# A change to a kernel

A Trainium2 kernel in raw Bass. Each change is traced through the code before it is run; then its result is given, and at the end why.

## The inputs

The reference program's inputs, by name, type and shape:

~~~text
x: float32 [32, 128, 128]
ctx_1024: float32 [32, 128, 128]
L0_xattn_Wg: float32 [128, 8]
L0_xattn_bg: float32 [8]
L0_xattn_W1: float32 [8, 128, 512]
L0_xattn_b1: float32 [8, 512]
L0_xattn_W2: float32 [8, 512, 128]
L0_xattn_b2: float32 [8, 128]
L0_ffn_Wg: float32 [16, 128]
L0_ffn_W1: float32 [16, 128, 128]
L0_ffn_b1: float32 [16, 128]
L0_ffn_W2: float32 [16, 128, 128]
L0_ffn_b2: float32 [16, 128]
L0_ffn_W3: float32 [16, 128, 128]
L0_ffn_b3: float32 [16, 128]
L1_xattn_Wq: float32 [128, 128]
L1_xattn_Wk: float32 [128, 128]
L1_xattn_Wv: float32 [128, 128]
L1_xattn_bv: float32 [128]
L1_xattn_Wo: float32 [128, 128]
L1_xattn_bo: float32 [128]
L1_ffn_ln_gamma: float32 [128]
L1_ffn_ln_beta: float32 [128]
L1_ffn_fc1_q: int32 [128, 512]
L1_ffn_fc1_scales: float32 [1, 512]
L1_ffn_fc1_bias: float32 [512]
L1_ffn_fc2_q: int32 [512, 128]
L1_ffn_fc2_scales: float32 [4, 128]
L1_ffn_fc2_bias: float32 [128]
~~~

## The kernel

This version passes the check below. Parts that the changes do not touch are left out, as marked.

~~~python
import numpy as np
import concourse.bass as bass
from concourse import mybir
from contextlib import ExitStack
F32 = mybir.dt.float32
F32R = mybir.dt.float32r
BF16 = mybir.dt.bfloat16
F16 = mybir.dt.float16
I32 = mybir.dt.int32
U32 = mybir.dt.uint32
ALU = mybir.AluOpType
ACT = mybir.ActivationFunctionType
AX = mybir.AxisListType.X
P = 128
NB = 8
BT = 512
NT = BT // P
TT = NB * NT
NH2 = 2
TH = TT // NH2
BH = NB // NH2
EPS = 1e-5
EA, FA = 8, 512
CA = FA // P
EB = 16
# ... lines 26 to 33 left out
RB = P + EB
NH, HD = 16, 8
HG = 4
SG = NH // HG
MASKED = -1e30
# ... lines 39 to 42 left out
def build(nc, x, ctxT, first, early, c_kv, c_ones, a_w1, a_b1, a_w2, b_w1, b_w3, b_last, b_w2, late, b_b2, c_w, d_fc1, d_fc2, d_scales, out):
    with ExitStack() as ctx:
        def sb(name, shape, dt=F32):
            return ctx.enter_context(nc.sbuf_tensor(name, shape, dt))
        def sem(name):
            return ctx.enter_context(nc.semaphore(name))
        hid_ps = [ctx.enter_context(nc.psum_tensor(f"hid_ps{k}", [P, BT], F32)) for k in range(4)]
        y_ps = [ctx.enter_context(nc.psum_tensor(f"y_ps{k}", [P, BT], F32)) for k in range(2)]
        cb_ps = ctx.enter_context(nc.psum_tensor("cb_ps", [P, BT], F32))
        tr_ps = ctx.enter_context(nc.psum_tensor("tr_ps", [P, BT], F32))
        xt_a = nc.dram_tensor("a_tokens", (TH * P, P), F32, kind="Internal").ap()
        xs_a = nc.dram_tensor("a_slots", (GA * BT, P), F32, kind="Internal").ap()
        ys_a = [nc.dram_tensor(f"a_rows{h}", (GA * BT, P), F32, kind="Internal").ap() for h in range(NH2)]
        xt_b = [nc.dram_tensor(f"b_tokens{h}", (TH * P, RB), F32, kind="Internal").ap() for h in range(NH2)]
        ys_b = [nc.dram_tensor(f"b_rows{h}", (GB * BT, P), F32, kind="Internal").ap() for h in range(NH2)]
        brow = nc.dram_tensor("bias_rows", (3, EA * P), BF16, kind="Internal").ap()
        k_half = nc.dram_tensor("k_halves", (2, NB * P, BT), F32, kind="Internal").ap()
        k_img = nc.dram_tensor("k_strips", (STEPS * P, BT), F32, kind="Internal").ap()
        v_img = nc.dram_tensor("v_rows", (NB * P, VW), F32, kind="Internal").ap()
        nought = nc.dram_tensor("nought", (P, NT * BT), F32, kind="Internal").ap()
        X = sb("X", [P, NB * BT])
# ... lines 64 to 74 left out
        zb = sb("zb", [P, 2, BT])
        sg = sb("sg", [P, 2, BT])
# ... lines 77 to 81 left out
        brows = sb("brows", [P, 8 * BT], BF16)
        rt = sb("rt", [P, 4 * TH * EB])
        ident = sb("ident", [P, P])
        ident16 = sb("ident16", [P, P], BF16)
        before16 = sb("before16", [P, P], BF16)
        ones16 = sb("ones16", [P, P], BF16)
        pick = sb("pick", [P, 3, P], BF16)
        pickcol = sb("pickcol", [P, 3])
        maskq = sb("maskq", [P, P], BF16)
        lower, upper = sb("lower", [P, EA, EA], BF16), sb("upper", [P, EA, EA], BF16)
        firsts = sb("firsts", [P, 2 * EA + GA * NT + 1])
        wga, bga, iot = firsts[:, 0:EA], firsts[:, EA:2 * EA], firsts[:, 2 * EA:]
# ... lines 94 to 96 left out
        reset = sb("reset", [P, TH * EB], BF16)
# ... lines 98 to 118 left out
        def spread(v, *dims):
            return bass.AP(v.tensor, v.offset, [list(v.ap[0])] + [list(d) for d in dims])
# ... lines 121 to 161 left out
        BIASW = EA * P // P
# ... lines 163 to 165 left out
        bias16 = zb[:, 1, 0:2 * BIASW].bitcast(BF16)[:, 0:3 * BIASW].rearrange("p (k w) -> p k w", k=3)
        gates = sb("gates", [P, NH2, 2, TH])
        gap = sb("gap", [P, NH2, TH])
        idx_a = sb("idx_a", [P, NH2, 2, TH], I32)
        idx_b = sb("idx_b", [P, NH2, 2, TH], I32)
        eid_a = sb("eid_a", [P, NH2, GA * NT], I32)
        eid_b = sb("eid_b", [P, NH2, GA * NT], I32)
        idx_sa = sb("idx_sa", [P, GA * NT], I32)
        idx_sb = sb("idx_sb", [P, NH2, GB * NT], I32)
        gsel = sb("gsel", [P, NH2, GB * NT, NG])
        w4 = sb("w4", [P, 3, NT, EG])
        wbs = spread(wide[:, 0, 0, P:P + EB], [RB, TH], [1, EB])
        small = sb("small", [P, 4, GA * NT])
        wtmp = small[:, 2:4].rearrange("p k n -> p (k n)")[:, 0:NT * EG * NG]
        mx8 = raw[:, 1, 0:8 * TH].rearrange("p (t k) -> p t k", t=TH)
        in_first, in_late = sem("in_first"), sem("in_late")
# ... lines 182 to 194 stand in the diff
        cleared = sem("cleared")
        filled_a = sem("filled_a")
        tab_a, tab_b = sem("tab_a"), [sem(f"tab_b{h}") for h in range(NH2)]
        hots, inv_mm, slots_ready = sem("hots"), sem("inv_mm"), sem("slots_ready")
        w_sel, row_a = sem("w_sel"), sem("row_a")
        var_s, rstd_s, xn_a, nb_ready = sem("var_s"), sem("rstd_s"), sem("xn_a"), sem("nb_ready")
# ... lines 201 to 266 left out
        def mm3(dst, wh, wl, xh, xl, start=True, stop=True):
# ... lines 268 to 270 left out
        class Chain:
# ... lines 272 to 276 left out
            def __call__(self, ins):
                ins.then_inc(dve, 1)
                self.n += 1
                self.eng.wait_ge(dve, self.base + self.n)
# ... lines 281 to 285 left out
        NRAW_A = len(raw_src)
        EQ = BT // P
        for src, wh, wl in ((b_w1, bw1h, bw1l), (b_w3, bw3h, bw3l)):
# ... lines 289 to 317 left out
        def tiles_of(q):
            return min(NT, SA - q % GA * NT) if q < QA else min(NT, SB - (q - QA) % GB * NT)
        def landed(q):
            if GA <= q < QA:
                return x_ld[q % 3], sum(16 for m in range(GA, q + 1) if m % 3 == q % 3)
            return x_got[q % 3], sum(16 * tiles_of(m) for m in range(q % 3, q + 1, 3) if not GA <= m < QA and m not in FIRST)
# ... lines 324 to 330 left out
        SPLIT_P = 4
        ctx2 = yg[:].rearrange("p r k v -> p (r k v)")
        HT = BH * BT
        block = ctx.enter_context(nc.Block())
        @block.sync
        def _(sp):
# ... lines 337 to 343 stand in the diff
                    sp.wait_ge(raw_lo[lo_engine(m)], lo_count(m))
                dst = raw_buf(k)[:, 0:raw_src[k][0].shape[1]]
                sp.dma_start(dst if k < NRAW_C else dst.bitcast(I32), raw_src[k][0]).then_inc(in_raw[raw_slot(k)], 16)
            def fill_a(g0, g1):
# ... lines 348 to 363 stand in the diff
            sp.wait_ge(cleared, 1)
            sp.dma_start(brows[6:9, 0:EA * P], brow).then_inc(bias_row, 16)
            sp.wait_ge(x_tile[2], 32)
            for b in range(BH, NB):
                sp.dma_start(X[:, b * BT:(b + 1) * BT].rearrange("p (t d) -> p t d", t=NT),
                             x[b * BT:(b + 1) * BT, :].rearrange("(t p) d -> p t d", p=P)).then_inc(in_x[BH], 16)
            sp.wait_ge(cleared, 2)
            for k in range(4):
                fill_a(k * GA // 4, (k + 1) * GA // 4)
            sp.dma_start(nought.rearrange("p (c d) -> p c d", d=BT), spread(sg[:, 1, :], [0, NT], [1, BT])).then_inc(filled_a, 16)
# ... lines 374 to 380 left out
            def load_ctx(i):
# ... lines 382 to 385 left out
                sp.dma_start(ctx2[:, u:u + BT], ctxT[:, b * BT:(b + 1) * BT]).then_inc(in_ctx[b % BH], 16)
# ... lines 387 to 393 left out
            def lay_k(i):
                b = KVB[i]
                sp.wait_ge(k_st[i % 2], 32 * (i // 2 + 1))
                for r in range(3):
                    dst = k_img[b * SG * P:(b + 1) * SG * P, :].rearrange("(n r) c -> n r c", r=4 * HD)
                    src = k_half[r // 2, b * P:(b + 1) * P, :].rearrange("(n r) c -> n r c", r=HD)
                    sp.dma_start(dst[:, r * HD:(r + 1) * HD, :], src).then_inc(k_done, 16)
# ... lines 401 to 411 left out
            def load_tail():
                sp.wait_ge(b_sum, NB - 1)
                sp.dma_start(scales[:], d_scales.rearrange("p (k n) -> p k n", k=2)).then_inc(in_aside, 16)
                load_raw(NRAW_C)
                load_raw(NRAW_C + 1)
# ... lines 417 to 420 left out
            def store_rows(q):
                if q < QA:
                    sp.wait_ge(a_y, 2 * q + 2)
                    h, g = divmod(q, GA)
                    dst = ys_a[h][g * BT:(g + 1) * BT, :]
                else:
                    sp.wait_ge(b_y, 2 * (q - QA) + 2)
                    h, g = divmod(q - QA, GB)
                    dst = ys_b[h][g * BT:(g + 1) * BT, :]
                sp.dma_start(dst.rearrange("(p j) d -> p (j d)", j=NT), yo[:, q % 2, :]).then_inc(y_st[q % 2], 16)
            sp.wait_ge(slots_ready, 1)
# ... lines 432 to 438 stand in the diff
            sp.dma_start(wkv, c_kv).then_inc(in_late, 16)
            for q in range(QA + QB):
# ... lines 441 to 499 left out
        def _(pool):
            g = nc.gpsimd
            n = 0
            def step(ins):
                nonlocal n
                ins.then_inc(const_step, 1)
                n += 1
                pool.wait_ge(const_step, n)
            g.memset(mhalf[:], -0.5)
            step(g.memset(ident[:], 0.0))
            step(g.affine_select(out=ident[:], in_=ident[:], compare_op=ALU.not_equal, fill=1.0, base=0,
                                 pattern=[[-1, P]], channel_multiplier=1))
            step(g.affine_select(out=less_last, in_=ident[:], compare_op=ALU.not_equal, fill=-1.0, base=1 - P,
                                 pattern=[[0, P]], channel_multiplier=1))
            g.memset(wide[:, :, :, P - 1:P], 1.0)
            step(g.memset(lower[:], 1.0))
            step(g.memset(upper[:], 1.0))
            step(g.affine_select(out=lower[:], in_=lower[:], compare_op=ALU.is_gt, fill=0.0, base=0,
                                 pattern=[[1, EA], [-1, EA]], channel_multiplier=0))
            step(g.affine_select(out=upper[:], in_=upper[:], compare_op=ALU.is_ge, fill=0.0, base=0,
                                 pattern=[[-1, EA], [1, EA]], channel_multiplier=0))
            g.memset(ones16[:], 1.0)
            step(g.memset(before16[:], 1.0))
# ... lines 523 to 535 stand in the diff
                g.tensor_tensor(rstds[:, t0:t0 + NT], vepss[:, t0:t0 + NT], mhalf[:, 0, :], ALU.pow).then_inc(rstd_s, 1)
            def split_low(k):
                _, wh, wl = raw_src[k]
                pool.wait_ge(raw_hi, k + 1)
                g.tensor_tensor(wl, raw_view(k), wh.bitcast(F32), ALU.subtract).then_inc(raw_lo[lo_engine(k)], 1)
            def scatter_a(b, lo=0, hi=2 * NT):
                i = b % BH
                if b == BH and lo == 0:
                    pool.wait_ge(idx_ready, 2)
                    pool.wait_ge(filled_a, 64)
                pool.wait_ge(xn_a, i + 1)
                for jk in range(lo, hi):
                    j, k = divmod(jk, 2)
# ... lines 549 to 556 stand in the diff
                    h = (q - QA) // GB
                    pool.wait_ge(slots_ready, h + 2)
                    pool.wait_ge(tab_b[h], 16)
                if q >= 3:
# ... lines 561 to 567 stand in the diff
                        h, gq = divmod(q - QA, GB)
                        src, rows, w = xt_b[h], idx_sb[:, h, gq * NT + j:gq * NT + j + 1], RB
                    g.indirect_dma_start(xr[:, q % 3, j * RB:j * RB + w], None, src,
                                         bass.IndirectOffsetOnAxis(ap=rows.bitcast(U32), axis=0)
                                         ).then_inc(x_tile[min(j, 2)] if q in FIRST else x_got[q % 3], 16)
# ... lines 573 to 589 left out
            def gather_b(b, lo=0, hi=2 * NT):
# ... lines 591 to 594 left out
                for jk in range(lo, hi):
# ... lines 596 to 600 left out
            def rows_b_landed(h):
                total = [0, 0]
                for q in range(QA + (h + 1) * GB):
# ... lines 604 to 617 stand in the diff
            gather_slots(4)
            gather_slots(5)
            power(6, 7)
# ... lines 621 to 623 left out
            gather_slots(6)
            scatter_a(5, 4, 8)
            gather_slots(7)
            scatter_a(6, 0, 4)
            gather_slots(8)
            scatter_a(6, 4, 8)
            gather_slots(9)
# ... lines 631 to 681 left out
            def mask_keys(s, b):
                pool.wait_ge(c_exp, NT * s + b + 1)
                g.affine_select(out=prob[b], in_=prob[b], compare_op=ALU.is_gt, fill=0.0, base=1,
                                pattern=[[0, HG], [P, P]], channel_multiplier=-(P + 1)).then_inc(c_mask, 1)
# ... lines 686 to 710 left out
        def ln_stats(eng, link, off):
# ... lines 712 to 719 left out
            nc.vector.scalar_tensor_tensor(veps[:, 1, :], veps[:, 0, :], EPS, mv[:, :, 1],
                                           op0=ALU.mult, op1=ALU.add).then_inc(var_ready, 1)
# ... lines 722 to 727 left out
        def _(eng):
# ... lines 729 to 732 left out
            def split_low(k):
                eng.wait_ge(raw_hi, k + 1)
                _, wh, wl = raw_src[k]
                v.tensor_tensor(wl, raw_view(k), wh.bitcast(F32), ALU.subtract).then_inc(raw_lo[lo_engine(k)], 1)
# ... lines 737 to 747 left out
            def tile_bases(E, tmpc):
# ... lines 749 to 752 left out
                tiles, base = (small[:, k, 0:E] for k in range(2))
# ... lines 754 to 757 left out
            def tile_experts(E, h, G, tmpc, eid):
                tiles, base, end, ef = (small[:, k, :] for k in range(4))
# ... lines 760 to 772 left out
            def place_rows(E, sel0, sel1, pp, tmpc, halves):
                excl, base = cb_ps[:, 0:TH * E], small[:, 1, :]
                posf, posi = slot_ints(tmpc)
                p0, p1 = (pp[:, k * TH * E:(k + 1) * TH * E].rearrange("p (t e) -> p t e", e=E) for k in range(2))
                link(v.scalar_tensor_tensor(p0, spread(base, [0, TH], [1, E]), float(P),
                                            excl.rearrange("p (t e) -> p t e", e=E), op0=ALU.mult, op1=ALU.add))
                link(v.tensor_tensor(p1, p0, sel1, ALU.mult))
                link(v.tensor_tensor(p0, p0, sel0, ALU.mult))
                link(v.tensor_reduce(posf, pp[:, 0:2 * TH * E].rearrange("p (t e) -> p t e", e=E), AX, ALU.add))
                link(v.tensor_copy(posi[:, 0], posf))
                if halves:
                    v.tensor_scalar(posi[:, 1], posi[:, 0], P - 1, None, ALU.bitwise_and)
                    link(v.tensor_scalar(posi[:, 2], posi[:, 0], 7, None, ALU.logical_shift_right))
                    v.tensor_copy(lohi16[:, 0:2 * TH], posi[:, 1])
                    link(v.tensor_copy(lohi16[:, 2 * TH:], posi[:, 2]))
# ... lines 788 to 795 left out
            def tile_hots(n, buf):
                hot = buf[:, 0:2 * TH * n].rearrange("p (k n) -> p k n", k=2 * TH)
                link(v.tensor_tensor(hot, spread(io16[:], [0, 2 * TH], [1, n]), spread(lohi16[:, 2 * TH:], [1, 2 * TH], [0, n]),
                                     ALU.is_equal))
                hot4 = buf[:, 0:2 * TH * n].rearrange("p (k t n) -> p k t n", k=2, t=TH)
                v.tensor_tensor(hot4, hot4, spread(id16[:], [0, 2], [1, TH], [0, n]), ALU.mult).then_inc(hots, 1)
            def row_hots(c, buf):
                v.tensor_tensor(buf.rearrange("p (k r) -> p k r", r=P), spread(io16[:], [0, TH], [1, P]),
                                spread(lohi16[:, c * TH:], [1, TH], [0, P]), ALU.is_equal).then_inc(hots, 1)
            def inverted(part, n, dst):
                eng.wait_ge(inv_mm, CH * (part + 1))
                v.tensor_copy(dst, cb_ps[:, 2 * P:2 * P + n]).then_inc(slots_ready, 1)
            lgas = [u.rearrange("p (t e) -> p t e", e=EA) for u in (rt[:, 0:TH * EA], sg[:, 0, 2 * TH * EA:3 * TH * EA])]
            mxa = rt[:, TH * EA:2 * TH * EA].rearrange("p (t e) -> p t e", e=EA)
            ixa = rt[:, 2 * TH * EA:3 * TH * EA].bitcast(U32).rearrange("p (t e) -> p t e", e=EA)
            ixf = rt[:, 3 * TH * EA:3 * TH * EA + 2 * TH].rearrange("p (k t) -> p k t", k=2)
            s0a, s1a = (rt[:, 3 * TH * EA + 2 * TH + k * TH * EA:3 * TH * EA + 2 * TH + (k + 1) * TH * EA]
                        .rearrange("p (t e) -> p t e", e=EA) for k in range(2))
# ... lines 814 to 823 stand in the diff
                    ins = v.max(mxa[:, t, :], lga[:, t, :])
                link(ins)
                v.tensor_tensor(gap[:, h], mxa[:, :, 1], mxa[:, :, 0], ALU.subtract).then_inc(exp_in, 1)
            def find_a(h):
                for t in range(TH):
                    ins = v.max_index(ixa[:, t, :], mxa[:, t, :], lgas[h][:, t, :])
                link(ins)
            def choose_a(h):
                v.tensor_copy(ixf[:, 0], ixa[:, :, 0])
                link(v.tensor_copy(ixf[:, 1], ixa[:, :, 1]))
                v.tensor_tensor(s0a, spread(iotan, [0, TH], [1, EA]), spread(ixf[:, 0], [1, TH], [0, EA]), ALU.is_equal)
                link(v.tensor_tensor(s1a, spread(iotan, [0, TH], [1, EA]), spread(ixf[:, 1], [1, TH], [0, EA]), ALU.is_equal))
                if h:
                    eng.wait_ge(counted, h)
                v.tensor_tensor(m16[:].rearrange("p (t e) -> p t e", e=EA), s0a, s1a, ALU.add).then_inc(chosen, 1)
# ... lines 839 to 843 left out
            def stats(b):
                t0 = (b % BH) * NT
                for t in range(NT):
                    ins = v.bn_stats(st[:, t, :], X[:, b * BT + t * P:b * BT + (t + 1) * P])
                link(ins)
                v.memset(carry[:], 0.0)
                for t in range(NT):
                    ins = v.bn_aggr(mvs[:, t0 + t, :], st[:, t, :])
                link(ins)
                v.tensor_scalar_add(vepss[:, t0:t0 + NT], mvs[:, t0:t0 + NT, 1], EPS).then_inc(var_s, 1)
            def apply_rows(b, dst, pitch):
                for t in range(NT):
                    tt = (b % BH) * NT + t
                    ins = v.tensor_scalar(dst[:, t * pitch:t * pitch + P - 1], X[:, b * BT + t * P:b * BT + (t + 1) * P - 1],
                                          mvs[:, tt, 0:1], rstds[:, tt:tt + 1], ALU.subtract, ALU.mult)
                return ins
            def apply_a(b):
                i = b % BH
                eng.wait_ge(rstd_s, b + 1)
                eng.wait_ge(tab_a, 16 * BH)
                apply_rows(b, wide[:, i].rearrange("p t d -> p (t d)"), RB).then_inc(xn_a, 1)
            def shifts(b, n=1):
                t0 = (b % BH) * NT
# ... lines 867 to 876 stand in the diff
            link(v.tensor_copy(bias16[:, 1], biasq[:, 0]))
# ... lines 878 to 909 stand in the diff
            def combine_a(b, k):
                h, i = divmod(b, BH)
                if k == 0:
                    eng.wait_ge(y_ld[b % 2], 16 * 2 * NT * (b // 2 + 1))
                for j in range(NT):
                    t = i * NT + j
                    xs = X[:, b * BT + j * P:b * BT + (j + 1) * P]
                    ins = v.scalar_tensor_tensor(xs, yg[:, b % 2, k, j * P:(j + 1) * P], gates[:, h, k, t:t + 1], xs,
                                                 op0=ALU.mult, op1=ALU.add)
                ins.then_inc(a_sum, 1)
                eng.wait_ge(a_sum, 2 * b + k + 1)
            def combine_b(b):
                eng.wait_ge(y_ld[b % 2], 16 * 2 * NT * (NB // 2 + b // 2 + 1))
                xs = X[:, b * BT:(b + 1) * BT]
                link(v.tensor_tensor(xs, xs, yg[:, b % 2, 0], ALU.add))
                v.tensor_tensor(xs, xs, yg[:, b % 2, 1], ALU.add).then_inc(b_sum, 1)
# ... lines 926 to 976 left out
            def add_b2(b):
                eng.wait_ge(b2_done, b + 1)
                xs = X[:, b * BT:(b + 1) * BT]
                v.tensor_tensor(xs, xs, cb_ps[:], ALU.add).then_inc(b2_sum, 1)
                eng.wait_ge(b2_sum, b + 1)
            def x_low_first(q, k):
                eng.wait_ge(s_xh, slots_done(q, k))
                js = slice(PIECES[k][0] * P, PIECES[k][1] * P)
                v.tensor_tensor(xTl[:, q % 2, js], tr_ps[:, js], xTh[:, q % 2, js].bitcast(F32), ALU.subtract).then_inc(s_xl, 1)
                if q >= QA:
# ... lines 987 to 993 left out
                    v.tensor_reduce(w4[:, q % 3, j0:j1, :].rearrange("p j e -> p (j e)"),
                                    wtmp[:, j0 * n:j1 * n].rearrange("p (n g) -> p n g", g=NG), AX, ALU.add).then_inc(w_sel, 1)
                    eng.wait_ge(w_sel, weights_done(q, k))
            def x_low(q):
# ... lines 998 to 1003 left out
                v.tensor_tensor(xTl[:, q % 2, :], tr_ps[:], xTh[:, q % 2, :].bitcast(F32), ALU.subtract).then_inc(s_xl, 1)
# ... lines 1005 to 1059 left out
            for n in range(NA):
# ... lines 1061 to 1075 left out
                for i in range(NB):
# ... lines 1077 to 1079 left out
                    if n == VAT[i] + 1:
# ... lines 1081 to 1083 left out
                        dst = v_out.rearrange("p (n d) -> p n d", d=HD + 1)[:, :, 0:HD]
# ... lines 1085 to 1189 left out
            def normalise(s):
# ... lines 1191 to 1195 left out
                dst = spread(att[:, (s // SG) % 2, (s % SG) * HG * HD:], [P, NT], [HD, HG], [1, HD])
# ... lines 1197 to 1212 left out
            for tau in range(-3, STEPS + 3):
# ... lines 1214 to 1244 left out
                if tau % SG == 2:
                    b = (tau + 6) // SG
                    if 1 <= b < NB:
                        eng.wait_ge(xTh_ready, C0 + b + 1)
                        v.tensor_tensor(xTl[:, b % 2, :], tr_ps[:], xTh[:, b % 2, :].bitcast(F32),
                                        ALU.subtract).then_inc(xTl_ready, 1)
# ... lines 1251 to 1253 left out
                if tau % SG == 3:
                    b = (tau - 7) // SG
                    if 0 <= b < NB - 1:
                        eng.wait_ge(back_done, C0 + b + 2)
                        xs = X[:, b * BT:(b + 1) * BT]
                        v.tensor_tensor(xs, xs, tr_ps[:], ALU.add).then_inc(x_updated, 1)
                        eng.wait_ge(x_updated, C0 + b + 2)
                    b = (tau + 5) // SG
                    if 0 <= b < NB:
                        eng.wait_ge(c_qh, b + 1)
                        v.tensor_tensor(headl, y_ps[1][:], headh.bitcast(F32), ALU.subtract).then_inc(c_ql, 1)
                if tau == 24:
                    eng.wait_ge(in_aside, 32)
                    for k in (NRAW_C, NRAW_C + 1):
                        eng.wait_ge(in_raw[raw_slot(k)], raw_landed(k))
                        slot = raw[:, k % 2, :]
                        v.scalar_tensor_tensor(slot, slot.bitcast(I32), -128.0, scales[:, k - NRAW_C, :],
                                               op0=ALU.add, op1=ALU.mult).then_inc(c_folds, 1)
                if tau == 25:
# ... lines 1273 to 1276 left out
                    v.tensor_tensor(b1d[:], b1d[:], cb_ps[:, 0:CD], ALU.add).then_inc(c_folds, 1)
# ... lines 1278 to 1286 left out
            def low_x(b):
                eng.wait_ge(xTh_ready, NB + b + 1)
                v.tensor_tensor(xTl[:, b % 2, :], tr_ps[:], xTh[:, b % 2, :].bitcast(F32), ALU.subtract).then_inc(xTl_ready, 1)
# ... lines 1290 to 1296 left out
            def low_d(b, c):
                eng.wait_ge(d_hh, CD * b + c + 1)
                v.tensor_tensor(dl[:, c, :], dhf[:, c % 2, :], dh[:, c, :].bitcast(F32), ALU.subtract).then_inc(d_hl, 1)
            def write_back(b):
                eng.wait_ge(back_done, NB + 2 + b)
                xs = X[:, (b % NB) * BT:(b % NB + 1) * BT]
                v.tensor_tensor(xs, xs, cb_ps[:], ALU.add).then_inc(x_updated, 1)
# ... lines 1304 to 1321 left out
        def _(eng):
# ... lines 1323 to 1328 left out
            def exps(h):
                eng.wait_ge(exp_in, h + 1)
                a.activation(gap[:, h], gap[:, h], ACT.Exp).then_inc(exp_done, 1)
            def load_x(b):
                a.dma_start(X[:, b * BT:(b + 1) * BT].rearrange("p (t d) -> p t d", t=NT),
                            x[b * BT:(b + 1) * BT, :].rearrange("(t p) d -> p t d", p=P)).then_inc(in_x[min(b, BH)], 16)
            def normal_rows(b, lo, hi, w):
                i = b % BH
                for t in range(lo, hi):
# ... lines 1338 to 1347 left out
            def unfold(k):
                eng.wait_ge(fold_mm, k + 1)
                a.activation(fold_buf(k)[0:P - 1, :], hid_ps[k % 4][0:P - 1, :], ACT.Copy).then_inc(folded, 1)
                eng.wait_ge(folded, k + 1)
# ... lines 1352 to 1366 stand in the diff
                if q >= 2 and k == 0:
                    if q - 1 <= QA:
                        eng.wait_ge(a_up, (first_a + [NA])[q - 1])
                    else:
                        eng.wait_ge(b_up, first_b[q - 1 - QA])
                js = slice(PIECES[k][0] * P, PIECES[k][1] * P)
                a.activation(xTh[:, q % 2, js], tr_ps[:, js], ACT.Copy).then_inc(s_xh, 1)
            def x_high(q):
# ... lines 1375 to 1380 left out
                a.activation(xTh[:, q % 2, :], tr_ps[:], ACT.Copy).then_inc(s_xh, 1)
            def relu(n):
# ... lines 1383 to 1385 left out
                a.activation(zb[:, n % 2, :], hid_ps[n % 2][:], ACT.Relu).then_inc(a_relu, 1)
# ... lines 1387 to 1392 left out
            def background(h, T):
                for i in range(BH):
# ... lines 1395 to 1409 left out
                    if T == LOG[h][i]:
                        eng.wait_ge(r_logits, b + 1)
                        a.activation(rt[:, i * NT * EB:(i + 1) * NT * EB], cb_ps[:, 0:NT * EB], ACT.Copy).then_inc(r_scores, 1)
                if T == SGM[h]:
                    eng.wait_ge(r_scores, BH * (h + 1))
                    a.activation(rt[:, 0:TH * EB], rt[:, 0:TH * EB], ACT.Sigmoid).then_inc(r_sgm, 1)
# ... lines 1416 to 1460 left out
            def gate(m):
# ... lines 1462 to 1464 left out
                a.activation(sg[:, m % 2, :], hid_ps[0][:], ACT.Silu).then_inc(b_sg, 1)
# ... lines 1466 to 1473 left out
            for m in range(NBT):
# ... lines 1475 to 1487 left out
                if T in B2A:
# ... lines 1489 to 1492 left out
                    a.activation(combT, cb_ps[0:EB, :], ACT.Copy).then_inc(b2_comb, 1)
# ... lines 1494 to 1497 left out
                elif T == 32:
                    eng.wait_ge(xT_done, C0 + 1)
                    a.activation(xTh[:, 0, :], tr_ps[:], ACT.Copy).then_inc(xTh_ready, 1)
# ... lines 1501 to 1511 left out
            for tau in range(-3, STEPS + 3):
# ... lines 1513 to 1520 left out
                if 0 <= tau - 1 < STEPS:
# ... lines 1522 to 1524 left out
                    a.activation(osb, y_ps[0][:], ACT.Copy).then_inc(c_osb, 1)
# ... lines 1526 to 1533 left out
                if tau % SG == 1:
                    b = (tau - 5) // SG
                    if 0 <= b < NB:
                        eng.wait_ge(c_ot, b + 1)
                        a.activation(ah, tr_ps[:], ACT.Copy).then_inc(c_ah, 1)
                if tau % SG == 2:
                    b = (tau + 6) // SG
                    if 1 <= b < NB:
                        eng.wait_ge(xT_done, C0 + b + 1)
                        a.activation(xTh[:, b % 2, :], tr_ps[:], ACT.Copy).then_inc(xTh_ready, 1)
                    b = (tau - 6) // SG
                    if 0 <= b < NB:
                        eng.wait_ge(c_wo, b + 1)
                        a.activation(accT[:, b % 2, :], y_ps[1][:], ACT.Identity, bias=bo[:, 0:1]).then_inc(acc_ready, 1)
# ... lines 1548 to 1551 left out
                if tau % SG == 3:
                    b = (tau + 5) // SG
                    if 0 <= b < NB:
                        eng.wait_ge(c_pq, b + 1)
                        a.activation(headh, y_ps[1][:], ACT.Copy).then_inc(c_qh, 1)
            def high_x(b):
                eng.wait_ge(xT_done, NB + b + 1)
                a.activation(xTh[:, b % 2, :], tr_ps[:], ACT.Copy).then_inc(xTh_ready, 1)
# ... lines 1560 to 1569 left out
            def halve(b):
                eng.wait_ge(d_down, CD * (b + 1))
                a.activation(accT[:, b % 2, :], y_ps[b % 2][:], ACT.Identity, bias=b2h[:, 0:1], scale=0.5).then_inc(acc_ready, 1)
# ... lines 1573 to 1584 left out
        def _(eng):
            t = nc.tensor
            eng.sem_inc(back_done, 1)
            def fwd():
                for k in range(NT):
                    ins = t.transpose(tr_ps[:, k * P:(k + 1) * P], xnt[:, k * P:(k + 1) * P], ident[:])
                ins.then_inc(xT_done, 1)
            def back(p):
# ... lines 1593 to 1600 stand in the diff
                        eng.wait_ge(in_ctx[BH], 16 * BH)
# ... lines 1602 to 1608 stand in the diff
                    t.matmul(cb_ps[:, c + s * E:c + TH * E], ones16[:], m16[:, 0:(TH - s) * E], start=False, stop=s == TH - 1)
                c += TH * E
                for s in range(TH):
                    ins = t.matmul(cb_ps[:, c:c + E], ones16[:], m16[:, s * E:(s + 1) * E], start=s == 0, stop=s == TH - 1)
                ins.then_inc(counted, 1)
            eng.wait_ge(in_first, 16)
            eng.wait_ge(consts, 1)
# ... lines 1616 to 1623 left out
            def fold(k):
                eng.wait_ge(in_raw[raw_slot(k)], raw_landed(k))
                if k >= 4:
# ... lines 1627 to 1641 stand in the diff
                t.load(regs[q % 3], eid[0:1, h, g * NT:(g + 1) * NT])
                return [t.snap(r, min_val=0, max_val=top) for r in regs[q % 3]]
            def slots_T_first(q, k):
# ... lines 1645 to 1648 left out
                for j in range(j0, j1):
                    ins = t.transpose(tr_ps[:, j * P:(j + 1) * P], xr[:, q % 3, j * RB:j * RB + P], ident[:])
# ... lines 1651 to 1680 left out
            def down_a(n):
# ... lines 1682 to 1690 left out
                t.matmul(y[:, c0:c0 + P], pick[:, 2, :], brows[:, bass.ds(e * P, P)], start=False, stop=True).then_inc(a_down, 1)
            def background(h, T):
                for i in range(BH):
                    b = h * BH + i
                    if T == FWD[h][i]:
# ... lines 1696 to 1698 left out
                        else:
                            eng.wait_ge(slots_ready, 1)
                            eng.wait_ge(idx_ready, NH2 + h)
# ... lines 1702 to 1704 left out
                        for k in range(NT):
                            ks = slice(k * P, (k + 1) * P)
                            ins = t.transpose(cb_ps[:, ks], wide[:, i, k, 0:P], ident[:])
                        ins.then_inc(r_fwd, 1)
                    if T == LOG[h][i]:
                        eng.wait_ge(r_xTf, b + 1)
                        for k in range(NT):
                            ins = t.matmul(cb_ps[:, k * EB:(k + 1) * EB], raw[:, 1, k * P:(k + 1) * P], wgb[:], start=True, stop=True)
                        ins.then_inc(r_logits, 1)
                if T == PRE[h]:
                    eng.wait_ge(chosen, NH2 + h + 1)
# ... lines 1716 to 1718 left out
                    if T == INV[h] + c // 2:
                        inverse(h + 1, c, GB * NT, yg[:, c // 2].rearrange("p k v -> p (k v)").bitcast(F16), rt[:].bitcast(F16))
# ... lines 1721 to 1727 stand in the diff
            up_a(1)
            slots_T_first(0, 2)
# ... lines 1730 to 1736 stand in the diff
                    down_a(n)
                if n + 2 < NA:
                    up_a(n + 2)
# ... lines 1740 to 1748 left out
                for i in range(NB):
                    b, u = KVB[i], i % 4 * BT
                    if n == KAT[i]:
                        if i >= 2:
                            eng.wait_ge(in_ctx[b % BH], 16 * (b // BH + 2))
# ... lines 1754 to 1758 left out
                        t.matmul(cb_ps[:], wkv[:, 0:P], ctx2[:, u:u + BT], start=True, stop=True).then_inc(kv_mm, 1)
# ... lines 1760 to 2080 left out
~~~

## The check

Each version is built for the chip and then run in the instruction-level simulator with its race detector on. The run must end, and the outputs must be finite and agree with the reference within bounds. A version can fail by a data race, a semaphore race, a deadlock, NaN or inf, wrong values, a read of memory that it has not written, or a refusal by the build. The simulator fills memory that was never written with NaN and refuses most reads of bytes that still belong to an earlier tile.

## Change 1, to the kernel above

~~~diff
--- before.py
+++ after.py
@@ -182,13 +182,14 @@
         in_ctx, in_x = [sem(f"in_ctx{k}") for k in range(BH + 1)], [sem(f"in_x{k}") for k in range(BH + 1)]
         in_raw = [sem(f"in_raw{k}") for k in range(4)]
         in_aside = sem("in_aside")
-        consts, const_step = sem("consts"), sem("const_step")
+        consts, picks, const_step = sem("consts"), sem("picks"), sem("const_step")
         raw_hi, raw_lo = sem("raw_hi"), [sem(f"raw_lo{k}") for k in range(2)]
         in_last, fold_mm, folded = sem("in_last"), sem("fold_mm"), sem("folded")
         b_folded = sem("b_folded")
         bias_row = sem("bias_row")
         biased = sem("biased")
         in_w2a, in_w2b = sem("in_w2a"), sem("in_w2b")
+        logits_part = sem("logits_part")
         logits_a, exp_in, exp_done = sem("logits_a"), sem("exp_in"), sem("exp_done")
         chosen, counted, idx_ready, eid_ready = sem("chosen"), sem("counted"), sem("idx_ready"), sem("eid_ready")
         dve = sem("dve")
@@ -337,7 +338,6 @@
             sp.dma_start(firsts[:], first).then_inc(in_first, 16)
             for b in range(BH):
                 sp.dma_start(X[:, HT + b * BT:HT + (b + 1) * BT], ctxT[:, b * BT:(b + 1) * BT]).then_inc(in_ctx[b], 16)
-            sp.dma_start(zb[:, 0, 0:BIASW + P], early).then_inc(in_aside, 16)
             def load_raw(k):
                 last = [m for m in range(k) if raw_slot(m) == raw_slot(k)][-1:] if k >= NRAW_A else []
                 for m in last:
@@ -348,16 +348,19 @@
                 src = spread(sg[:, 1, :], [0, (g1 - g0) * NT], [1, P])
                 rows = xs_a[g0 * BT:g1 * BT, :]
                 sp.dma_start(rows.rearrange("(p j) d -> p j d", p=P), src).then_inc(filled_a, 16)
-            for k in range(NRAW_A):
+            for k in range(2):
+                load_raw(k)
+            sp.dma_start(zb[:, 0, 0:BIASW + P], early).then_inc(in_aside, 16)
+            for k in range(2, NRAW_A):
                 load_raw(k)
             sp.dma_start(staged[P - 1:P, NRAW_A * BT:(NRAW_A + EA) * BT], a_b1).then_inc(in_last, 16)
+            for b in range(BH, NB):
+                c = (b - BH) * BT
+                sp.dma_start(ctx2[:, c:c + BT], ctxT[:, HT + c:HT + c + BT]).then_inc(in_ctx[BH], 16)
             sp.wait_ge(bias_row, 1)
             sp.dma_start(brow.rearrange("k (p j) -> p k j", p=P), bias16).then_inc(bias_row, 16)
             for e in range(0, EA, 2):
                 sp.dma_start(w2a[:, e * FA:(e + 2) * FA], a_w2[:, e * FA:(e + 2) * FA]).then_inc(in_w2a, 16)
-            for b in range(BH, NB):
-                c = (b - BH) * BT
-                sp.dma_start(ctx2[:, c:c + BT], ctxT[:, HT + c:HT + c + BT]).then_inc(in_ctx[BH], 16)
             sp.dma_start(lates[:], late).then_inc(in_late, 16)
             sp.dma_start(b2b[:], b_b2).then_inc(in_late, 16)
             sp.wait_ge(bias_row, 17)
@@ -432,7 +435,7 @@
             load_raw(NRAW_A)
             load_raw(NRAW_A + 1)
             sp.dma_start(w2b, b_w2).then_inc(in_w2b, 16)
-            sp.wait_ge(logits_a, NH2)
+            sp.wait_ge(logits_a, 1)
             for i in (2, 3):
                 load_ctx(i)
             sp.wait_ge(filled_a, 80)
@@ -523,13 +526,6 @@
             step(g.affine_select(out=before16[:], in_=before16[:], compare_op=ALU.is_gt, fill=0.0, base=0,
                                  pattern=[[1, P]], channel_multiplier=-1))
             g.memset(veps[:], 1.0).then_inc(consts, 1)
-            g.memset(brows[:].bitcast(F32), 0.0).then_inc(cleared, 1)
-            step(g.memset(reset[:], 1.0))
-            g.memset(reset[:].rearrange("p (t e) -> p t e", e=EB)[:, :, 0:1], 0.0)
-            step(g.memset(maskq[:], 0.0))
-            step(g.affine_select(out=maskq[:], in_=maskq[:], compare_op=ALU.is_gt, fill=MASKED, base=0,
-                                 pattern=[[-1, P]], channel_multiplier=1))
-            g.memset(maskq[0:1, 0:1], 0.0).then_inc(consts, 1)
             def power(b, count):
                 t0 = (b % BH) * NT
                 pool.wait_ge(var_s, count)
@@ -549,8 +545,8 @@
                     t = i * NT + j
                     g.indirect_dma_start(xs_a, bass.IndirectOffsetOnAxis(ap=idx_a[:, 1, k, t:t + 1].bitcast(U32), axis=0),
                                          wide[:, i, j, 0:P], None).then_inc(scat, 16)
-            def gather_slots(q):
-                if q == 0:
+            def gather_slots(q, lo=0, hi=NT):
+                if q == 0 and lo == 0:
                     pool.wait_ge(slots_ready, 1)
                     pool.wait_ge(tab_a, 16 * BH)
                 if q >= QA and (q - QA) % GB == 0:
@@ -561,7 +557,7 @@
                     pool.wait_ge(s_xT, groups_done(q - 3))
                 if q - 3 >= QA:
                     pool.wait_ge(w_sel, weights_done(q - 3))
-                for j in range(tiles_of(q)):
+                for j in range(lo, min(hi, tiles_of(q))):
                     if q < GA:
                         src, rows, w = xt_a, idx_sa[:, q * NT + j:q * NT + j + 1], P
                     else:
@@ -604,14 +600,25 @@
                     total[q % 2] += 16
                 for s in range(2):
                     pool.wait_ge(y_st[s], total[s])
-            g.memset(sg[:, 1, :], 0.0).then_inc(cleared, 1)
             power(0, 1)
             power(1, 2)
-            for k in range(SPLIT_P):
-                split_low(k)
             power(2, 3)
+            g.memset(brows[:].bitcast(F32), 0.0).then_inc(cleared, 1)
+            step(g.memset(reset[:], 1.0))
+            g.memset(reset[:].rearrange("p (t e) -> p t e", e=EB)[:, :, 0:1], 0.0)
+            step(g.memset(maskq[:], 0.0))
+            step(g.affine_select(out=maskq[:], in_=maskq[:], compare_op=ALU.is_gt, fill=MASKED, base=0,
+                                 pattern=[[-1, P]], channel_multiplier=1))
+            g.memset(maskq[0:1, 0:1], 0.0).then_inc(consts, 1)
+            g.memset(sg[:, 1, :], 0.0).then_inc(cleared, 1)
             power(3, 4)
-            for q in range(4):
+            split_low(0)
+            split_low(1)
+            gather_slots(0, 0, 2)
+            split_low(2)
+            split_low(3)
+            gather_slots(0, 2, NT)
+            for q in range(1, 4):
                 gather_slots(q)
             power(4, 5)
             power(5, 6)
@@ -814,10 +821,26 @@
             ppa = sg[:, 0, 0:2 * TH * EA]
             tmp0, tmpa = zb[:, 0, :], xnt[:]
             def biased_a(h):
-                eng.wait_ge(logits_a, h + 1)
+                eng.wait_ge(logits_a, h)
                 lgp = y_ps[h][:, 0:TH * EA].rearrange("p (t e) -> p t e", e=EA)
                 v.tensor_tensor(lgas[h], lgp, spread(bga[:], [0, TH], [1, EA]), ALU.add).then_inc(biased, 1)
-                eng.wait_ge(biased, h + 1)
+                eng.wait_ge(biased, h + 2)
+            def biased_part(k):
+                eng.wait_ge(logits_part, k + 1)
+                ts = slice(k * (TH // 2), (k + 1) * (TH // 2))
+                lgp = y_ps[0][:, 0:TH * EA].rearrange("p (t e) -> p t e", e=EA)
+                v.tensor_tensor(lgas[0][:, ts], lgp[:, ts], spread(bga[:], [0, TH // 2], [1, EA]), ALU.add).then_inc(biased, 1)
+                eng.wait_ge(biased, k + 1)
+            def best_part(k):
+                for t in range(k * (TH // 2), (k + 1) * (TH // 2)):
+                    ins = v.max(mxa[:, t, :], lgas[0][:, t, :])
+                link(ins)
+            def find_part(k):
+                for t in range(k * (TH // 2), (k + 1) * (TH // 2)):
+                    ins = v.max_index(ixa[:, t, :], mxa[:, t, :], lgas[0][:, t, :])
+                link(ins)
+            def gap_of(h):
+                v.tensor_tensor(gap[:, h], mxa[:, :, 1], mxa[:, :, 0], ALU.subtract).then_inc(exp_in, 1)
             def best_a(h):
                 lga = lgas[h]
                 for t in range(TH):
@@ -867,10 +890,20 @@
                 tiles = slice(t0, t0 + n * NT)
                 v.scalar_tensor_tensor(nbias[:, tiles], mvs[:, tiles, 0], -1.0, rstds[:, tiles],
                                        op0=ALU.mult, op1=ALU.mult).then_inc(nb_ready, 1)
-            eng.wait_ge(in_x[0], 16)
-            stats(0)
+            eng.wait_ge(const_step, 2)
+            v.tensor_copy(ident16[:], ident[:])
+            link(v.tensor_reduce(pickcol[:], ident[:, 0:9].rearrange("p (s k) -> p s k", s=3), AX, ALU.add))
+            v.tensor_copy(pick[:], spread(pickcol[:], [1, 3], [0, P])).then_inc(picks, 1)
+            for b in range(3):
+                eng.wait_ge(in_x[b], 16)
+                stats(b)
+            eng.wait_ge(in_first, 16)
+            biased_part(0)
+            best_part(0)
+            find_part(0)
+            eng.wait_ge(rstd_s, 2)
+            shifts(0, 2)
             eng.wait_ge(in_aside, 16)
-            eng.wait_ge(in_first, 16)
             v.tensor_copy(io16[:], io128)
             link(v.tensor_copy(bias16[:, 0], biasr[:]))
             link(v.tensor_tensor(biasq[:, 0], biasr[:], bias16[:, 0], ALU.subtract))
@@ -878,32 +911,24 @@
             link(v.tensor_tensor(biasq[:, 1], biasq[:, 0], bias16[:, 1], ALU.subtract))
             v.tensor_copy(bias16[:, 2], biasq[:, 1]).then_inc(bias_row, 1)
             v.tensor_scalar(id16[:], iotan[:, 0:TH], float(P), rowid, ALU.mult, ALU.add)
-            eng.wait_ge(in_x[1], 16)
-            stats(1)
-            biased_a(0)
-            best_a(0)
-            find_a(0)
+            biased_part(1)
+            best_part(1)
+            gap_of(0)
+            find_part(1)
             choose_a(0)
-            for b in range(2, BH):
-                eng.wait_ge(in_x[b], 16)
-                stats(b)
-            eng.wait_ge(rstd_s, 2)
-            shifts(0, 2)
+            eng.wait_ge(in_x[3], 16)
+            stats(3)
             eng.wait_ge(counted, 1)
             tile_bases(EA, tmp0)
-            place_rows(EA, s0a, s1a, ppa, tmp0, True)
             eng.wait_ge(rstd_s, BH)
             shifts(2, 2)
+            place_rows(EA, s0a, s1a, ppa, tmp0, True)
             tile_hots(GA * NT, yo[:].rearrange("p k v -> p (k v)").bitcast(F16))
             row_hots(0, flat(xr[:])[:, 0:TH * P // 2].bitcast(F16))
             row_hots(1, raw[:].rearrange("p k v -> p (k v)").bitcast(F16))
             row_index(0, tmp0, idx_a)
             inverted(0, GA * NT, idx_sa[:])
             tile_experts(EA, 0, GA, tmp0, eid_a)
-            eng.wait_ge(consts, 1)
-            link(v.tensor_copy(ident16[:], ident[:]))
-            link(v.tensor_reduce(pickcol[:], ident[:, 0:9].rearrange("p (s k) -> p s k", s=3), AX, ALU.add))
-            v.tensor_copy(pick[:], spread(pickcol[:], [1, 3], [0, P])).then_inc(consts, 1)
             for k in range(SPLIT_P, NRAW_A):
                 split_low(k)
             biased_a(1)
@@ -1352,15 +1377,15 @@
                 if k == 0:
                     eng.wait_ge(in_last, 16)
                 split_high(k)
-            for k in range(EA // 2):
-                unfold(k)
             eng.wait_ge(nb_ready, 1)
             table_a(0)
             table_a(1)
+            for k in range(3):
+                unfold(k)
             eng.wait_ge(nb_ready, 2)
             table_a(2)
             table_a(3)
-            for k in range(EA // 2, EA):
+            for k in range(3, EA):
                 unfold(k)
             def x_high_first(q, k):
                 eng.wait_ge(s_xT, slots_done(q, k))
@@ -1593,8 +1618,8 @@
                 for k in range(NT):
                     ins = t.transpose(tr_ps[:, k * P:(k + 1) * P], accT[:, p, k * P:(k + 1) * P], ident[:])
                 ins.then_inc(back_done, 1)
-            def logits(h):
-                for k in range(TH):
+            def logits(h, lo=0, hi=TH):
+                for k in range(lo, hi):
                     if h == 0 and k % NT == 0:
                         eng.wait_ge(in_ctx[k // NT], 16)
                     if h and k == 0:
@@ -1602,7 +1627,10 @@
                     c = k * EA
                     src = ctx2 if h else X[:, HT:]
                     ins = t.matmul(y_ps[h][:, c:c + EA], src[:, k * P:(k + 1) * P], wga[:], start=True, stop=True)
-                ins.then_inc(logits_a, 1)
+                    if h == 0 and (k + 1) % (TH // 2) == 0:
+                        ins.then_inc(logits_part, 1)
+                if h and hi == TH:
+                    ins.then_inc(logits_a, 1)
             def prefix(E, c):
                 t.matmul(cb_ps[:, c:c + TH * E], before16[:], m16[:, 0:TH * E], start=True, stop=False)
                 for s in range(1, TH):
@@ -1627,15 +1655,19 @@
                     eng.wait_ge(folded, k - 3)
                 t.matmul(hid_ps[k % 4][:], less_last, raw_buf(k), start=True, stop=True).then_inc(fold_mm, 1)
             logits(0)
-            for k in range(EA // 2):
+            for k in range(3):
                 fold(k)
             eng.wait_ge(chosen, 1)
             prefix(EA, 0)
-            for k in range(EA // 2, EA):
+            fold(3)
+            logits(1, 0, 8)
+            for k in range(4, EA):
                 fold(k)
             for c in range(CH):
                 inverse(0, c, GA * NT, flat((xr[:], raw[:])[c // 2]).bitcast(F16), flat(yo[:]).bitcast(F16))
-            logits(1)
+                if c == 1:
+                    logits(1, 8, 12)
+            logits(1, 12, TH)
             regs = [[t.alloc_register(f"expert{s}_{j}") for j in range(NT)] for s in range(3)]
             def experts(eid, ready, h, g, q, top):
                 eng.wait_ge(eid_ready, ready)
@@ -1721,7 +1753,8 @@
             slots_T_first(0, 0)
             eng.wait_ge(raw_lo[0], EA - SPLIT_P)
             eng.wait_ge(raw_lo[1], SPLIT_P)
-            eng.wait_ge(consts, 3)
+            eng.wait_ge(consts, 2)
+            eng.wait_ge(picks, 1)
             eng.wait_ge(bias_row, 33)
             up_a(0)
             slots_T_first(0, 1)
@@ -1730,7 +1763,7 @@
             turn_a(0)
             eng.wait_ge(in_w2a, 16 * (EA // 2))
             eng.wait_ge(in_late, 32)
-            eng.wait_ge(biased, NH2)
+            eng.wait_ge(biased, NH2 + 1)
             for n in range(NA):
                 h, T = divmod(n, SA)
                 if n == SA - 1:
~~~

### Trace

1. The hunks, in diff order.
   - New semaphores `picks` and `logits_part`.
   - The SP load `early` (`zb[:,0]`, `in_aside`) moves behind two raw loads. The second `ctx2` loads move ahead of the `bias_row` wait. SP waits for `logits_a` 1 instead of 2.
   - Pool: the memsets of `brows`, `reset`, `maskq` and `sg[:,1]` move behind `power(2, 3)`. `gather_slots` takes a tile range, and `split_low(2)`, `(3)` move between two halves of gather 0.
   - Vector: the first-half routing splits into two parts of 8 tiles through `y_ps[0]`, `lgas[0]`, `mxa` and `ixa`. `ident16` and `pick` are built early. `stats` and `shifts` are reordered.
   - Scalar: tables 0 and 1 precede the unfolds, which split 3/5.
   - PE: `logits` is sliced, `fold(3)` moves, and the `consts`, `picks` and `biased` waits change.

2. Constants. NB=8 and NT=4 give TT=32, TH=16 and BH=4. `SPLIT_P` is 4. The PE waits `raw_lo[0]` for `EA - SPLIT_P` = 4 and `raw_lo[1]` for 4, as before. Pool still runs `split_low` for 0, 1, 2, 3.

3. Is `ident` complete when Vector copies it? Pool's `mhalf` memset has no step. `step(g.memset(ident...))` makes `const_step` 1 and the `affine_select` makes it 2. Vector waits for 2. Later Pool instructions only read `ident`. `pickcol` is linked before `pick` reads it, and `pick` increments `picks`. PE waits for `picks` 1, so both writes are ordered before `pick` is used.

4. `consts` now receives one increment at `veps` and one after `maskq`, 2 in all. The changed PE wait is 2. No printed wait asks for 3. Waits in omitted lines cannot be checked.

5. Semaphore values of the routing. `logits(0)` increments `logits_part` after k=7 and k=15. `biased_part(0)` waits for 1 and produces `biased` 1. `biased_part(1)` waits for 2 and produces 2. `biased_a(1)` waits `logits_a >= 1` and then `biased >= 3`. PE waits for `NH2 + 1` = 3. `logits_a` is incremented only by the call with h=1 and hi=TH. Thus SP's wait for 1 covers every read of `ctx2` by those logits, including k=12..15.

6. Does a part read tiles before they exist? Part 0 reads columns 0..63, and part 1 reads 64..127 into `lgas[0][:, 8:16]`. `best_part` and `find_part` each end in `link`. `gap_of(0)` follows `best_part(1)`, so all 16 maxima exist. `choose_a(0)` follows `find_part(1)`. The data is complete at each point.

7. Can PE write `y_ps[0]` while part 0 is read? After k=7 PE goes on to k=8..15 in columns 64..127, held only by `in_ctx[2]` and `in_ctx[3]`. Vector reads columns 0..63 once `logits_part` is 1. No byte is shared, but the bank and quadrants are, and nothing orders the two. The Trainium skill on PSUM says a TensorE write and a VectorE read of one bank and quadrant at once raise a collision, disjoint columns included. Vector first has three `stats` calls with their loads and the `in_first` wait, which tends to put the read late, but that is timing and not an order. A bank-level checker would object and a byte-level one would not. This stays open.

8. Vector and Pool progress. `shifts(0, 2)` needs `rstd_s` 2, from `power(0, 1)` and `power(1, 2)`, which need `var_s` 2. Three `stats` have run. `power(2, 3)` needs 3, also available. `stats(3)` runs after `choose_a(0)` and before `rstd_s` 4 is awaited, and does not need it. Pool then reaches `power(3, 4)` before any gather. No cycle appears.

9. PE and Scalar progress. `fold(0..2)` need no unfold. `fold(4)`, `(5)`, `(6)` need `folded` 1, 2, 3, supplied by the three unfolds after `nb_ready` 1. `fold(7)` needs `folded` 4, from `unfold(3)`, which follows `nb_ready` 2. That comes from `shifts(2, 2)`, now ahead of `place_rows` and dependent on `counted` 1 and `rstd_s` 4. `prefix` supplies `counted` before `fold(3)`, so the chain ends. The inverses then wait for hots that Vector can produce.

10. Early second logits. `logits(1, 0, 8)` waits at k=0 for `in_ctx[BH]` at `16 * BH` = 64. SP issues those four loads before waiting for `bias_row`. The 8..12 and 12..16 calls are in sequence behind the same wait. They write `y_ps[1]`, while `inverse` targets `cb_ps`. Vector reads `y_ps[1]` only after `logits_a` 1.

11. Late clears. SP waits for `cleared` 1 before filling `brows` and 2 before using `sg[:,1]` as zeros. Both increments keep their order. `reset` is now written after `power(2, 3)`. `tile_bases(EA)` is ordered by `rstd_s` 2 only, but `reset` has EB width and the body is omitted. No printed read of it is early. `lower` and `upper` precede all powers.

12. Gather ranges for q=0 are j=0,1 and then j=2,3, with one increment each: `x_tile[0]`, `x_tile[1]`, and `x_tile[2]` twice. SP's wait for 32 on `x_tile[2]` still holds. Raw split 2 needs `raw_hi` 3, which Scalar produces after `nb_ready` 1 and before its `nb_ready` 2 wait, and raw split 3 needs `raw_hi` 4, which follows `nb_ready` 2. PE needs `raw_lo[1]` 4 only after tile 0, so it blocks neither gather.

13. The early bias load is awaited through `in_aside` 16 before `io16` and `bias16`. Part 0 and `iotan` use `firsts`, covered by `in_first`. `tmp0` overwrites `zb[:,0]` only after Vector has consumed `biasr`.

14. Counts, data dependences and progress close. The riskiest new access is the part 0 read in step 7. Its bytes are closed by `eng.wait_ge(logits_part, k + 1)`, but its bank is not separated from later matmuls. The printed evacuation `store_rows` waits for two `a_y` increments per tile group, which is compatible with partial bank evacuation but does not settle it. The forecast leans to a pass, with a bank conflict as the main alternative.

Verdict before the run: it passes the check (chance of passing: 64 in 100).

### Result

The version failed with a data race.

~~~text
PsumBankConflict: PSUM bank conflict (core 0): DVE READ(y_ps0) and the earlier PE WRITE(y_ps0) both use PSUM bank 4, partitions 0-31, and nothing orders them: the earlier instruction is PE instruction #12 and engine DVE is only synchronized with PE instructions through #8.
Prior Instruction I-7319 :  PE Matmult out=[dt.float32@y_ps0_set+88:[[512, 128], [1, 8]]] in=[dt.float32@firsts_set:[[57, 128], [1, 8]], dt.float32@X_set+3456:[[4096, 128], [1, 128]]] start_tensor_calc=True stop_tensor_calc=True tile_size=(128, 128) tile_position=(0, 0) 
Current Instruction I-2111 : DVE TensorTensor wait:S[logits_part]>=1 out=[dt.float32@rt_set:[[1024, 128], [1, 64]]] in=[dt.float32@y_ps0_set:[[512, 128], [1, 64]], dt.float32@firsts_set+8:[[57, 128], [0, 8], [1, 8]]] op=AluOpType.add  update:S[biased]++1
~~~

## Trying a fix

Step 7 found it: `biased_part(0)` (I-2111, `logits_part` 1, PE #8) reads `y_ps0` while `logits(0)` writes k=11 (PE #12, column 88). Tiles 8..15 need another bank; `y_ps[1]` is free until PE passes `chosen` 1, after `biased` 2.

~~~diff
--- before.py
+++ after.py
@@ -829,5 +829,5 @@
                 eng.wait_ge(logits_part, k + 1)
                 ts = slice(k * (TH // 2), (k + 1) * (TH // 2))
-                lgp = y_ps[0][:, 0:TH * EA].rearrange("p (t e) -> p t e", e=EA)
+                lgp = y_ps[k][:, 0:TH * EA].rearrange("p (t e) -> p t e", e=EA)
                 v.tensor_tensor(lgas[0][:, ts], lgp[:, ts], spread(bga[:], [0, TH // 2], [1, EA]), ALU.add).then_inc(biased, 1)
                 eng.wait_ge(biased, k + 1)
@@ -1627,5 +1627,5 @@
                     c = k * EA
                     src = ctx2 if h else X[:, HT:]
-                    ins = t.matmul(y_ps[h][:, c:c + EA], src[:, k * P:(k + 1) * P], wga[:], start=True, stop=True)
+                    ins = t.matmul(y_ps[max(h, k // (TH // 2))][:, c:c + EA], src[:, k * P:(k + 1) * P], wga[:], start=True, stop=True)
                     if h == 0 and (k + 1) % (TH // 2) == 0:
                         ins.then_inc(logits_part, 1)
~~~

Each half of `logits(0)` then has its own bank, and `logits_part` covers all writes there before the read. `logits(1, 0, 8)` reuses `y_ps[1]` only after `chosen` 1, which follows the `biased` 2 wait. No count changes and no wait is added, so no cycle arises. The remaining risk is a fault the first one hid: an omitted `consts` wait, or storage shared with the late Pool splits or the early `ctx2` loads. Chance of passing: 77 in 100.

The patched version passed the check.

The run confirms that giving each half of `logits(0)` its own bank removes the conflict and that no other fault shows; it did not take place on a chip. The patch cures the fault without a new wait, and the early part 0 routing stays. It gives up `y_ps[1]` as a bank untouched by the first half, which is free at that point. The two edits were tested only together.

## Why change 1 failed

The rule that decides the case is on the Trainium skill's PSUM page: accesses of two engines are to be guarded by bank × quadrant, not by address. Before the change, `biased_a(0)` waited for `logits_a` 1, raised after the last matmul of the half, so no write to the bank was left.

On a chip the skill gives `PSUM_COLLISION` and mostly wrong read data if the two accesses overlap. Whether the three `stats` calls would always keep them apart is timing (not run).

The trace in hindsight. Step 7 found the exact conflict: "the bank and quadrants are, and nothing orders the two". It then left it open between "a bank-level checker" and "a byte-level one". The check as printed names a data race but does not say whether bank conflicts count as one. The cited skill page, however, counts disjoint columns of one bank as a collision, so an access pair that nothing orders should have been treated as a fault before the run.

Step 14 went wrong in weighing. It wrote that the bytes were closed by `eng.wait_ge(logits_part, k + 1)`, admitted that the bank was not, and still forecast a pass. Its appeal to `store_rows` was also false support. That function waits for `a_y` and stores `yo`, which is SBUF, so it says nothing about evacuating part of a PSUM bank.

The counts for `biased`, `folded` and the first gather's `x_tile` increments recount correctly. The patched version passed with all of them unchanged, so the check found no second fault behind the first.

To carry over. When a wait for a whole PSUM result is split so that one engine reads early columns, check whether another engine may still read or write the same bank and quadrant with nothing to order the two. Disjoint columns do not order or separate the accesses.
